# A change to a kernel

A Trainium2 kernel in Tile. Each change is traced through the code before it is run; then its result is given, and at the end why.

## The inputs

From the reference program:

~~~python
kernel_name = 'mk_conv_preact_d4_conv_nchw256_9e8b74'
~~~

The reference program's inputs, by name, type and shape:

~~~text
x: float32 [3, 256, 48, 48]
L0_conv_cv1_w: float32 [256, 256]
L0_conv_cv1_g: float32 [256]
L0_conv_cv1_b: float32 [256]
L0_conv_cv1_m: float32 [256]
L0_conv_cv1_v: float32 [256]
L0_conv_n1_g: float32 [2, 128]
L0_conv_n1_b: float32 [2, 128]
L0_conv_qkv_w: float32 [2, 384, 128]
L0_conv_qkv_b: float32 [2, 384]
L0_conv_proj_w: float32 [2, 128, 128]
L0_conv_proj_b: float32 [2, 128]
L0_conv_n2_g: float32 [2, 128]
L0_conv_n2_b: float32 [2, 128]
L0_conv_f1_w: float32 [2, 256, 128]
L0_conv_f1_b: float32 [2, 256]
L0_conv_f2_w: float32 [2, 128, 256]
L0_conv_f2_b: float32 [2, 128]
L0_conv_cv2_w: float32 [256, 512]
L0_conv_cv2_g: float32 [256]
L0_conv_cv2_b: float32 [256]
L0_conv_cv2_m: float32 [256]
L0_conv_cv2_v: float32 [256]
L1_conv_routing_ws: float32 [256, 8]
L1_conv_weight: float32 [8, 256, 256, 3, 3]
L2_conv_weight: float32 [256, 256, 3, 3]
L2_conv_bias: float32 [256]
L3_conv_norm_w: float32 [256]
L3_conv_norm_b: float32 [256]
L3_conv_in_proj_w: float32 [1024, 256]
L3_conv_conv_w: float32 [512, 1, 4]
L3_conv_conv_b: float32 [512]
L3_conv_x_proj_w: float32 [48, 512]
L3_conv_dt_proj_w: float32 [512, 16]
L3_conv_dt_proj_b: float32 [512]
L3_conv_A_log: float32 [512, 16]
L3_conv_D_param: float32 [512]
L3_conv_out_proj_w: float32 [256, 512]
~~~

## The kernel

This version passes the check below. Parts that the changes do not touch are left out, as marked.

~~~python
import numpy as np
from contextlib import ExitStack
import concourse.bass as bass
import concourse.tile as tile
from concourse import mybir
from concourse.masks import make_identity
from concourse._compat import with_exitstack
F32 = mybir.dt.float32
I32 = mybir.dt.int32
AF = mybir.ActivationFunctionType
ALU = mybir.AluOpType
AX = mybir.AxisListType
# ... lines 13 to 22 left out
CH = 384
# ... lines 24 to 84 left out
):
# ... lines 86 to 96 left out
        at = VEC_AT[name] + i
# ... lines 98 to 131 left out
    def norm_steps(views, mat, psum, tag, stats=None, known=None):
        n = len(views)
        mv = known
        if known is None:
            mv = small.tile([P, 2, 2], F32, name="mv")
        for i, view in enumerate(views if known is None else ()):
            if stats is None:
# ... lines 139 to 253 left out
        at = (0 if h == 0 else HR + 1) * PW
# ... lines 255 to 302 left out
    with ExitStack() as l0:
# ... lines 304 to 436 left out
        with ExitStack() as p2:
# ... lines 438 to 444 left out
            for i in range(NB):
# ... lines 446 to 502 left out
                def attention(kts):
# ... lines 504 to 535 left out
                    def sum_strip(old, src, z):
                        at = z * P % old.n
                        for h in range(HEADS):
                            nc.tensor.matmul(
                                old.den[h * HD : (h + 1) * HD, at : at + P], ones[:, :HD],
                                src[:, h, z * P : (z + 1) * P],
                                start=src is old.p and z == 0, stop=src is old.part and z == 3,
# ... lines 543 to 570 left out
                    def normalise(old):
# ... lines 572 to 613 left out
                    def plan_of(at):
# ... lines 615 to 619 left out
                        after_short = old is not None and old.groups < NT
                        last = at == len(jobs) - 1
                        if old:
# ... lines 623 to 628 left out
                            if not short:
                                put(15, normalise, old)
                        if after_short:
                            put(4, normalise, known[at - 2])
# ... lines 633 to 682 left out
                    for at, job in enumerate(jobs):
# ... lines 684 to 687 left out
                        for group in range(k.groups):
# ... lines 689 to 699 left out
                            if (g, c, group) in asides:
                                got = next(asides[g, c, group], None)
                                if got is not None:
# ... lines 703 to 729 left out
                    for z in waiting:
                        done = known[z]
                        normalise(done)
# ... lines 733 to 736 left out
                def attend_exact(g, kt):
                    for nt in range(NT):
                        q = queries(g, nt * P, P)
                        acc = psa.tile([P, 512], F32, name="acc")
                        for h in range(HEADS):
# ... lines 742 to 767 left out
                            for m0 in range(0, NT, 4):
                                k = min(4, NT - m0)
                                pt = one().rearrange("p (j n) -> p j n", j=4)
                                for j in range(k):
                                    nc.tensor.transpose(
                                        pt[:, j, :], pr[:, (m0 + j) * P : (m0 + j + 1) * P], ident
# ... lines 774 to 776 left out
                                for j in range(k):
                                    nc.tensor.matmul(
                                        acc[r, :P],
                                        vt[:, m0 + j, g * P + h * HD : g * P + (h + 1) * HD],
                                        ptb[:, j, :], start=m0 + j == 0, stop=m0 + j == NT - 1,
# ... lines 782 to 819 left out
                if i + 1 < NB:
                    next_wn, next_qkb = {}, {}
                    held = None
                    for b in ORDER:
                        for c in range(NCH):
                            f = hidden(b, c)
                            if held is not None:
# ... lines 827 to 863 left out
        def concatenated(b, c, yc, xc):
# ... lines 865 to 876 left out
            both = xs[b][:, :, c * CH : (c + 1) * CH]
            nc.gpsimd.tensor_tensor(both, both, xc, ALU.add)
# ... lines 879 to 896 left out
        for n, b in enumerate(ORDER):
            held = None
            for c in range(NCH):
                f = hidden(b, c)
                if held is not None:
# ... lines 902 to 938 left out
        at = 0
# ... lines 940 to 949 left out
    def w3_rooms():
        block = upools[0].tile([P, 6, 3, CT, 256], F32, name="u")
        block = block.rearrange("p a b c d -> p (a b c d)")
        w3v.update(divide(
            block, ("w3sb", P, (NW3,)), ("winx", P, (CT, DI * P)), ("taps", P, (DI, DCONV, P)), ("convc", P, (DI * DCONV,)),
            ("amat", P, (DI * DS,)), ("rep", P, (4, 32)), ("less", P, (2, P)), ("zero", P, (8,)),
            ("xn0", P, (CT, XH)), ("xn1", P, (CT, XH)), ("xi", P, (3, XH)),
            ("dtsb", DTR + 1, (DI * P,)),
        ))
        rooms["xn"] = [w3v["xn0"], w3v["xn1"]]
        pieces = [wst.tile([P, 3 * 256], F32, name="wconv") for _ in range(6)]
        halves = [t.rearrange("p (t n) -> p t n", t=2) for t in pieces]
        for name, got in zip(("xg", "sq", "ot"), (halves[:2], halves[2:3], halves[3:5])):
            rooms[name] = got
        rooms["dbc"] = [halves[5][:96, j, :] for j in range(2)]
    def w3_loads():
        nc.sync.dma_start(w3v["w3sb"], w3)
        nc.sync.dma_start(w3v["dtsb"], dtw)
        nc.sync.dma_start(w3v["winx"], w3x.rearrange("(t p) n -> p t n", p=P))
        nc.sync.dma_start(w3v["convc"], convw)
        nc.scalar.activation(w3v["amat"], v("A_log", 0, DI * DS), AF.Exp)
        nc.vector.tensor_scalar(w3v["amat"], w3v["amat"], -1.0, None, ALU.mult)
        for r in range(4):
            nc.vector.tensor_reduce(
                w3v["rep"][:, r, :], ident.rearrange("p (q d) -> p d q", d=32), AX.X, ALU.add
            )
        nc.vector.tensor_tensor(w3v["less"][:, 0, :], ident, mean2, ALU.subtract)
        nc.vector.tensor_scalar(w3v["less"][:, 1, :], mean2, -1.0, None, ALU.mult)
        nc.vector.memset(w3v["zero"], 0.0)
    def x2_rooms():
        block = xpools[2].tile([P, CT, N], F32, name="x2").rearrange("p a b -> p (a b)")
        for name, t in divide(
            block, ("u", P, (DI, CH)), ("dtu", P, (DI, CH)), ("dt", P, (DI, CH))
        ):
            rooms[name] = [t]
    def tap_matrices(m):
        for k in range(DCONV):
            at = m * DCONV + k
            nc.scalar.activation(
                w3v["taps"][:, m, k, :], ident, AF.Copy, scale=w3v["convc"][:, at : at + 1]
            )
    def x1_rooms():
        block = xpools[1].tile([P, CT, N], F32, name="x1").rearrange("p a b -> p (a b)")
        for name, t in divide(
            block, ("bc0", P, (4, CH)), ("bc1", P, (4, CH)), ("sz", P, (DI, CH))
        ):
            rooms[name] = [t]
    def w(name, at, n):
        a = W3_AT[name] + at
        return w3v["w3sb"][:, a : a + n]
    todo = [(b, c) for b in ORDER for c in range(NCH)]
    def fetch(at):
        k = chunks[at] = Chunk()
        k.at = at
        k.b, k.c = todo[at]
        k.before = chunks.get(at - 1)
        k.xg = room(k, "xg")
        nc.sync.dma_start(k.xg, xd[k.b][:, :, k.c * CH : (k.c + 1) * CH])
    class Chunk:
        pass
    whole = [psg.tile([P, 512], F32, name=f"ps_g{j}") for j in range(2)]
    bank = [t[:, :CH] for t in whole]
    def group_scale(k):
        sc, sh = norm3[k.b]
        for ct in range(CT):
            nc.scalar.activation(
                k.xg[:, ct, :], k.xg[:, ct, :], AF.Identity,
                bias=sh[:, ct : ct + 1], scale=sc[:, ct : ct + 1],
            )
    def less_mean(k):
        for to in range(CT):
            for ct in range(CT):
                nc.tensor.matmul(
                    bank[to], w3v["less"][:, int(to != ct), :], k.xg[:, ct, :],
                    start=ct == 0, stop=ct == CT - 1,
                )
    def square_mean(k):
        for ct in range(CT):
            nc.tensor.matmul(
                bank[1], mean2, k.sq[:, ct, :], start=ct == 0, stop=ct == CT - 1
            )
# ... lines 1031 to 1036 stand in the diff
        var = bank[1]
        nc.scalar.activation(var, var, AF.Ln, bias=epst)
        nc.scalar.activation(var, var, AF.Exp, scale=-0.5)
    def normalise(k):
        rs = bank[1].unsqueeze(1).broadcast_to([P, CT, CH])
        nc.vector.tensor_tensor(k.xg, k.xg, rs, ALU.mult)
    def tokens(k):
        xn = k.xn = room(k, "xn")
        if k.c == 0:
            nc.gpsimd.memset(xn[:, :, : DCONV - 1], 0.0)
        else:
            nc.scalar.copy(xn[:, :, : DCONV - 1], k.before.xn[:, :, CH:])
        for ct in range(CT):
            nc.scalar.activation(
                xn[:, ct, DCONV - 1 :], k.xg[:, ct, :], AF.Identity,
                bias=v("norm_b", ct), scale=v("norm_w", ct),
            )
    def project_x(k, m):
        for ct in range(CT):
            nc.tensor.matmul(
                whole[m % 2][:, :XH], w3v["winx"][:, ct, m * P : (m + 1) * P], k.xn[:, ct, :],
                start=ct == 0, stop=ct == CT - 1,
            )
    def take_x(k, m):
        nc.scalar.copy(w3v["xi"][:, m % 3, :], whole[m % 2][:, :XH])
    def taps(k, m):
        for tap in range(DCONV):
            nc.tensor.matmul(
                bank[m % 2], w3v["taps"][:, m, tap, :], w3v["xi"][:, m % 3, tap : tap + CH],
                start=tap == 0, stop=tap == DCONV - 1,
            )
    def take_u(k, m):
        if m == 0:
            k.u = room(k, "u")
        nc.scalar.activation(
            k.u[:, m, :], bank[m % 2], AF.Identity, bias=v("conv_b", m)
        )
    def silu(t):
        nc.scalar.activation(t, t, AF.Silu)
        exp_ln_tables()
    def project_u(k):
        for m in range(DI):
            nc.tensor.matmul(
                bank[0][:96], w("x", m * 96, 96), k.u[:, m, :],
                start=m == 0, stop=m == DI - 1,
            )
    def take_dbc(k):
        dbc = k.dbc = room(k, "dbc")
        nc.scalar.activation(
            dbc, bank[0][:96], AF.Identity, bias=ident[:96, DTR : DTR + 1]
        )
        bcd = dram.tile([2, DS, CH], F32, name="bcd")
        k.bc = []
        for j in range(2):
            nc.sync.dma_start(bcd[j], dbc[32 * (j + 1) : 32 * (j + 1) + DS, :])
            t = room(k, f"bc{j}")
            for i in range(4):
                src = bcd[j].rearrange("(g i) n -> i g n", i=4)[i : i + 1]
                nc.sync.dma_start(t[32 * i : 32 * i + 32], src.broadcast_to([32, 4, CH]))
            k.bc.append(t)
        k.dt = room(k, "dt")
        k.dtu = room(k, "dtu")
    def project_dt(k, m0):
        for j in range(2):
            m = m0 + j
            nc.tensor.matmul(
# ... lines 1103 to 1113 stand in the diff
            m, pdt = m0 + j, bank[j]
            nc.vector.scalar_tensor_tensor(pdt, pdt, 0.0, k.dt[:, m, :], ALU.max, ALU.add)
            nc.vector.tensor_tensor(k.dtu[:, m, :], pdt, k.u[:, m, :], ALU.mult)
    def keep_dt(k, m0):
        for j in range(2):
            nc.scalar.copy(k.dt[:, m0 + j, :], bank[j])
        if m0 == 0:
            k.dtd, k.dtud = {}, {}
        d = k.dtd[m0] = dram.tile([P, 2, CH], F32, name=f"dtd{m0}")
        nc.sync.dma_start(d, k.dt[:, m0 : m0 + 2, :])
        d = k.dtud[m0] = dram.tile([P // 2, 2, CH], F32, name=f"dtud{m0}")
        nc.sync.dma_start(d, k.dtu[P // 2 :, m0 : m0 + 2, :])
    def project_z(k, m, j):
        for ct in range(CT):
            nc.tensor.matmul(
                bank[j], w("in", ct * 512 + m * P, P), k.xn[:, ct, DCONV - 1 :],
                start=ct == 0, stop=ct == CT - 1,
            )
    def take_z(k, m, j):
        if m == 0:
            k.sz = room(k, "sz")
        nc.scalar.copy(k.sz[:, m, :], bank[j])
    def project_y(k, mo, lo=0, hi=DI):
        if lo == 0:
            nc.tensor.matmul(bank[mo], ident, k.ot[:, mo, :], start=True, stop=False)
        for m in range(lo, hi):
            nc.tensor.matmul(
                bank[mo], w("out", m * 256 + mo * P, P), k.sz[:, m, :],
                start=False, stop=m == DI - 1,
            )
    def residual(k):
        k.ot = room(k, "ot")
        nc.sync.dma_start(k.ot, xd[k.b][:, :, k.c * CH : (k.c + 1) * CH])
    def store(k, mo):
        nc.scalar.copy(k.ot[:, mo, :], bank[mo])
        nc.sync.dma_start(
            out[k.b, mo * P : (mo + 1) * P, k.c * CH : (k.c + 1) * CH], k.ot[:, mo, :]
# ... lines 1151 to 1163 stand in the diff
        (1, DONE, 1, lambda k: take_x(k, 1)),
        (1, DONE, 1, lambda k: taps(k, 0)),
        (1, LATE, 1, lambda k: taps(k, 1)),
        (2, DONE, 1, lambda k: take_u(k, 0)),
# ... lines 1168 to 1175 stand in the diff
        (5, MID, 1, lambda k: take_u(k, 3)),
        (7, LATE, 1, lambda k: silu(k.u)),
# ... lines 1178 to 1194 stand in the diff
        (7, PE_, -1, lambda k: project_y(k, 1)),
        (8, MID, -1, lambda k: store(k, 1)),
# ... lines 1197 to 1208 stand in the diff
            if (when, where) == (j, place) and 0 <= at + rel < len(todo):
                stage(chunks[at + rel])
    def early_preparation():
        while (2, 1) not in stored:
            yield
        fetch(0)
        x2_rooms()
        k = chunks[0]
        yield
        while 2 not in norm3:
            yield
        group_scale(k)
        yield
# ... lines 1222 to 1227 stand in the diff
        tap_matrices(1)
        yield
        inverse_root(k)
        yield
        normalise(k)
        tokens(k)
        fetch(1)
        yield
        for m0 in (0, 2):
            for m in (m0, m0 + 1):
                project_x(k, m)
            yield
            for m in (m0, m0 + 1):
                take_x(k, m)
            if m0 == 0:
                tap_matrices(2)
                tap_matrices(3)
            yield
            for m in (m0, m0 + 1):
                taps(k, m)
            yield
            take_u(k, m0)
            take_u(k, m0 + 1)
            if m0 == 0:
                yield
        nc.scalar.activation(k.u, k.u, AF.Silu)
        yield
# ... lines 1255 to 1260 stand in the diff
        k = chunks[0]
        while 1 not in norm3 or (1, 1) not in stored:
            yield
        x1_rooms()
        project_u(k)
        yield
        take_dbc(k)
        yield
# ... lines 1269 to 1275 stand in the diff
            keep_dt(k, m)
            yield
        for m in (0, 2):
            for j in range(2):
                project_z(k, m + j, j)
            yield
            for j in range(2):
                take_z(k, m + j, j)
            yield
    with ExitStack() as l1:
        upools[1] = l1.enter_context(tc.tile_pool(name="up1", bufs=1))
        tmp = l1.enter_context(tc.tile_pool(name="tmp", bufs=2))
        ps = l1.enter_context(tc.tile_pool(name="ps1", bufs=5, space=PSUM))
        pss = l1.enter_context(tc.tile_pool(name="ps1s", bufs=1, space=PSUM))
        def products(u, vt, m, i):
            pc = ps.tile([P, 512], F32, tag="c", name="ps_c")
            for ct in range(CT):
                for dy in range(3):
                    nc.tensor.matmul(
                        pc[:, :HN], u[:, i, dy, ct, m * P : (m + 1) * P],
                        vt[:, i, ct, dy * TW : dy * TW + HN],
                        start=ct == 0 and dy == 0, stop=ct == CT - 1 and dy == 2,
                    )
            between()
            return pc[:, :HN]
        def output(b, h, m, u, vt, bias):
            xj = xs[b][:, m, :].rearrange("p (j n) -> p j n", j=4)[:, :, h * HN : (h + 1) * HN]
            tt, stt = nc.vector.tensor_tensor, nc.vector.scalar_tensor_tensor
            sums = []
            for i, j in ((1, 3), (4, 5)):
                pa, pb = products(u, vt, m, i), products(u, vt, m, j)
                cb = tmp.tile([P, HN], F32, name="cb")
                nc.scalar.copy(cb, pb)
                add = tmp.tile([P, HN], F32, name=f"add{i}")
                tt(add, pa, cb, ALU.add)
                sub = tmp.tile([P, HN], F32, name=f"sub{i}")
                tt(sub, pa, cb, ALU.subtract)
                sums += [add, sub]
            p, q, r, s = sums
            for k, (minus, more, f) in enumerate(((p, r, 1.0), (q, s, 2.0), (p, r, 4.0), (q, s, 8.0))):
                if bias is None:
                    tt(xj[:, k], xj[:, k], minus, ALU.subtract)
                else:
                    stt(xj[:, k], xj[:, k], bias[:, m : m + 1], minus, ALU.add, ALU.subtract)
                stt(xj[:, k], more, f, xj[:, k], ALU.mult, ALU.add)
            for i, k, f in ((0, 0, 1.5), (2, 3, 6.0)):
                stt(xj[:, k], products(u, vt, m, i), f, xj[:, k], ALU.mult, ALU.add)
        units = [(layer, b) for layer in range(2) for b in ORDER]
        beside = {0: mixed(1, upools[1], True), 1: mixed(0, upools[0], True), 2: plain(upools[1])}
        halves = [(k, h) for k in range(len(units)) for h in range(2)]
        def moments(b):
            mv = small.tile([P, 2, 2], F32, name="mv")
            less = small.tile([P, CT], F32, name="lessm")
            waste = pad.tile([P, 4, CT * (HR + 2) * PW + 2], F32, name="xpad")
            waste = waste.rearrange("p j n -> p (j n)")[:, :N]
            for ct in range(CT):
                nc.scalar.activation(
                    waste, xs[b][:, ct, :], AF.Identity, scale=1.0 / N,
                    accum_out=mv[:, ct, 0:1],
                )
                nc.scalar.activation(
                    less[:, ct : ct + 1], mv[:, ct, 0:1], AF.Identity, scale=-1.0 / HW
                )
                nc.scalar.activation(
                    waste, xs[b][:, ct, :], AF.Square, bias=less[:, ct : ct + 1],
                    scale=1.0 / HW, accum_out=mv[:, ct, 1:2],
                )
            return mv
        def next_norm(layer, b):
            last = layer and b == ORDER[-1]
            known = None if last else moments(b)
            for _ in range(9):
                yield
            _, sc, sh = yield from group_norm_steps(b, pss, "s", known=known)
            if layer == 0:
                norms[b] = sixth(sc, sh)
            else:
                keep = const.tile([P, 2, CT], F32, name=f"norm3{b}")
                nc.vector.tensor_copy(keep[:, 0, :], sc)
                nc.vector.tensor_copy(keep[:, 1, :], sh)
# ... lines 1356 to 1386 left out
        for n, (k, h) in enumerate(halves):
# ... lines 1388 to 1394 left out
            for m in range(2):
# ... lines 1396 to 1398 left out
                if m == 0 and behind is not None:
# ... lines 1400 to 1415 left out
    with ExitStack() as l3:
# ... lines 1417 to 1549 left out
        for s, (at, m, h) in enumerate(steps):
            if m == 0 and h == 1 and at + 2 <= last:
                fetch(at + 2)
            for part in range(8):
# ... lines 1554 to 1563 left out
                if part % 4 == 0:
                    run(at, j, BEGIN)
                if part % 4 == 1:
                    run(at, j, MID)
                if part % 4 == 2:
                    run(at, j, DONE)
                if h == 1 and part == 7 and s >= 3:
                    gate(*steps[s - 3][:2])
                if part % 4 == 3:
                    run(at, j, LATE)
                if part == 3:
                    run(at, j, PE_)
# ... lines 1576 to 1579 left out
            run(at, 4 * m + 2 * h + 1, PE_)
# ... lines 1581 to 1596 left out
def keep_order(tc, listed, mark):
# ... lines 1598 to 1601 left out
    before = {}
    start = next(i for i in reversed(range(len(listed))) if listed[i] is mark)
# ... lines 1604 to 1617 left out
        before[e] = ins.name
# ... lines 1619 to 1686 left out
~~~

## The check

Each version is built for the chip and then run in the instruction-level simulator with its race detector on. The run must end, and the outputs must be finite and agree with the reference within bounds. A version can fail by a data race, a semaphore race, a deadlock, NaN or inf, wrong values, a read of memory that it has not written, or a refusal by the build. The simulator fills memory that was never written with NaN and refuses most reads of bytes that still belong to an earlier tile. Tile gives a tile its slot at its first write; tiles of one tag take their slots in the order in which the code first writes them, while other ready work may be reordered; a deadlock over slots is found when the kernel is built.

## Change 1, to the kernel above

~~~diff
--- before.py
+++ after.py
@@ -1031,6 +1031,7 @@
     def centre(k):
         for ct in range(CT):
             nc.scalar.copy(k.xg[:, ct, :], bank[ct])
+    def squares(k):
         k.sq = room(k, "sq")
         nc.scalar.activation(k.sq, k.xg, AF.Square)
     def inverse_root(k):
@@ -1103,11 +1104,14 @@
                 bank[j], w3v["dtsb"][:, m * P : (m + 1) * P], k.dbc[: DTR + 1, :],
                 start=True, stop=True,
             )
-    def softplus(k, m0):
-        both = k.dt[:, m0 : m0 + 2, :]
+    def take_abs(k, m0):
         for j in range(2):
             nc.scalar.activation(k.dt[:, m0 + j, :], bank[j], AF.Abs)
+    def exp_of(k, m0):
+        both = k.dt[:, m0 : m0 + 2, :]
         nc.scalar.activation(both, both, AF.Exp, scale=-1.0)
+    def log_of(k, m0):
+        both = k.dt[:, m0 : m0 + 2, :]
         nc.scalar.activation(both, both, AF.Ln, bias=1.0)
     def take_dt(k, m0):
         for j in range(2):
@@ -1151,13 +1155,14 @@
         )
     BEGIN, MID, DONE, LATE, PE_ = range(5)
     plan = [
-        (12, MID, 2, group_scale),
-        (12, PE_, 2, less_mean),
-        (13, LATE, 2, centre),
-        (13, PE_, 2, square_mean),
-        (14, MID, 2, inverse_root),
-        (15, MID, 2, normalise),
-        (15, LATE, 2, tokens),
+        (11, DONE, 2, group_scale),
+        (12, BEGIN, 2, less_mean),
+        (12, LATE, 2, centre),
+        (13, BEGIN, 2, squares),
+        (13, BEGIN, 2, square_mean),
+        (13, LATE, 2, inverse_root),
+        (14, MID, 2, normalise),
+        (14, LATE, 2, tokens),
         (0, PE_, 1, lambda k: project_x(k, 0)),
         (0, PE_, 1, lambda k: project_x(k, 1)),
         (1, MID, 1, lambda k: take_x(k, 0)),
@@ -1168,8 +1173,8 @@
         (2, DONE, 1, lambda k: project_x(k, 2)),
         (2, LATE, 1, lambda k: take_u(k, 1)),
         (2, LATE, 1, lambda k: project_x(k, 3)),
-        (3, LATE, 1, lambda k: take_x(k, 2)),
-        (3, LATE, 1, lambda k: taps(k, 2)),
+        (3, DONE, 1, lambda k: take_x(k, 2)),
+        (3, DONE, 1, lambda k: taps(k, 2)),
         (4, BEGIN, 1, lambda k: take_x(k, 3)),
         (4, BEGIN, 1, lambda k: taps(k, 3)),
         (4, DONE, 1, lambda k: take_u(k, 2)),
@@ -1178,17 +1183,19 @@
         (8, BEGIN, 1, project_u),
         (8, LATE, 1, take_dbc),
         (8, PE_, 1, lambda k: project_dt(k, 0)),
-        (9, LATE, 1, lambda k: softplus(k, 0)),
-        (10, DONE, 1, lambda k: take_dt(k, 0)),
-        (10, LATE, 1, lambda k: keep_dt(k, 0)),
-        (10, PE_, 1, lambda k: project_dt(k, 2)),
-        (11, LATE, 1, lambda k: softplus(k, 2)),
-        (12, MID, 1, lambda k: take_dt(k, 2)),
-        (12, DONE, 1, lambda k: keep_dt(k, 2)),
+        (9, MID, 1, lambda k: take_abs(k, 0)),
+        (9, DONE, 1, lambda k: exp_of(k, 0)),
+        (9, LATE, 1, lambda k: log_of(k, 0)),
+        (10, BEGIN, 1, lambda k: take_dt(k, 0)),
+        (10, MID, 1, lambda k: keep_dt(k, 0)),
+        (10, MID, 1, lambda k: project_dt(k, 2)),
+        (10, LATE, 1, lambda k: take_abs(k, 2)),
+        (11, BEGIN, 1, lambda k: exp_of(k, 2)),
+        (11, MID, 1, lambda k: log_of(k, 2)),
+        (11, LATE, 1, lambda k: take_dt(k, 2)),
+        (12, BEGIN, 1, lambda k: keep_dt(k, 2)),
     ]
     after = [
-        (0, MID, 0, lambda k: k.at and take_z(k, 2, 0)),
-        (0, MID, 0, lambda k: k.at and take_z(k, 3, 1)),
         (2, MID, -1, residual),
         (5, BEGIN, -1, lambda k: project_y(k, 0)),
         (6, MID, -1, lambda k: store(k, 0)),
@@ -1197,12 +1204,14 @@
     ]
     last_of_all = [(3, LATE, 0, lambda k: silu(k.sz))]
     gating = [
-        (13, PE_, 1, lambda k: project_z(k, 0, 0)),
-        (14, DONE, 1, lambda k: take_z(k, 0, 0)),
-        (14, PE_, 1, lambda k: project_z(k, 1, 0)),
-        (15, MID, 1, lambda k: take_z(k, 1, 0)),
-        (15, PE_, 1, lambda k: project_z(k, 2, 0)),
-        (15, PE_, 1, lambda k: project_z(k, 3, 1)),
+        (13, BEGIN, 1, lambda k: project_z(k, 0, 0)),
+        (13, PE_, 1, lambda k: project_z(k, 1, 0)),
+        (13, LATE, 1, lambda k: take_z(k, 0, 0)),
+        (14, DONE, 1, lambda k: take_z(k, 1, 0)),
+        (14, DONE, 1, lambda k: project_z(k, 2, 0)),
+        (14, PE_, 1, lambda k: project_z(k, 3, 1)),
+        (15, MID, 1, lambda k: take_z(k, 2, 0)),
+        (15, DONE, 1, lambda k: take_z(k, 3, 1)),
     ]
     def run(at, j, place):
         for when, where, rel, stage in after + plan + gating + last_of_all:
@@ -1222,6 +1231,7 @@
         less_mean(k)
         yield
         centre(k)
+        squares(k)
         tap_matrices(0)
         yield
         square_mean(k)
@@ -1255,6 +1265,8 @@
         k = chunks[1]
         for stage in (group_scale, less_mean, centre, square_mean, inverse_root, normalise):
             stage(k)
+            if stage is centre:
+                squares(k)
             yield
         tokens(k)
         yield
@@ -1269,7 +1281,9 @@
         for m in (0, 2):
             project_dt(k, m)
             yield
-            softplus(k, m)
+            take_abs(k, m)
+            exp_of(k, m)
+            log_of(k, m)
             yield
             take_dt(k, m)
             yield
~~~

### Trace

1. Hunks, in diff order.
- `centre` is split. `squares` now holds `k.sq = room(k, "sq")` and the Square activation.
- `softplus` is split into `take_abs`, `exp_of` and `log_of`, all on `k.dt[:, m0:m0+2]`. `take_abs` reads `bank[0]` and `bank[1]`.
- `plan`, norm chain (rel 2): `group_scale` to 11 DONE, `less_mean` to 12 BEGIN, `centre` to 12 LATE, `squares` and `square_mean` to 13 BEGIN, `inverse_root` to 13 LATE, `normalise` to 14 MID, `tokens` to 14 LATE.
- `take_x(2)` and `taps(2)` move from 3 LATE to 3 DONE.
- dt chain (rel 1): it now runs from 9 MID to 12 BEGIN, ending in `keep_dt(k, 2)`.
- `after` loses the two `take_z` entries. `gating` now spans 13 BEGIN to 15 DONE and takes all four z blocks.
- The early generators call the split functions in sequence.
- No new pool tag, shape or semaphore. The contended objects are the two PSUM tiles `whole[0]` and `whole[1]`, seen as `bank[0]` and `bank[1]`.

2. Order of places. The main loop runs BEGIN at `part % 4 == 0`, then MID, DONE and LATE. PE_ follows at `part == 3`, or after the part loop for odd j. So within each j the order is BEGIN, MID, DONE, LATE, PE_. Inside one place, `for when, where, rel, stage in after + plan + gating + last_of_all` gives list order: `after`, then `plan` top to bottom, then `gating`.

3. Split functions: is any name read before it is set? `k.sq` is set in `squares`, listed ahead of `square_mean` at the same (13, BEGIN). The early path calls `squares(k)` right after `centre(k)` for chunk 0. For chunk 1 it does so through `if stage is centre`. `both` is rebuilt in both `exp_of` and `log_of`. Every reader has its writer.

4. Banks for j = 0 to 8, with chunk `at + 1` as k.
- 0 PE_: `project_x` fills banks 0 and 1.
- 1 MID and DONE take them; `taps(0)` goes to bank 0 at DONE and `taps(1)` to bank 1 at LATE.
- 2 DONE: `take_u(0)`, then `project_x(2)` in bank 0. 2 LATE: `take_u(1)`, then `project_x(3)` in bank 1.
- 3 DONE: `take_x(2)`, `taps(2)` in bank 0. 4 BEGIN: `take_x(3)`, `taps(3)` in bank 1. 4 DONE: `take_u(2)`.
- 5 BEGIN: `project_y(0)` in bank 0; 5 MID `take_u(3)` empties bank 1. 6 MID stores bank 0.
- 7 PE_: `project_y(1)` in bank 1. 8 BEGIN: `project_u` in bank 0. 8 MID stores bank 1; 8 LATE `take_dbc` reads bank 0.
Each bank is read before its next writer, so the earlier `taps(2)` is harmless.

5. Banks for j = 8 PE_ to 11. `project_dt(0)` fills both banks. `take_abs(0)` is at 9 MID, exp at DONE, ln at LATE. 10 BEGIN `take_dt(0)` forms max(pdt, 0) + dt in place in the bank. At 10 MID the list has `keep_dt(0)` before `project_dt(2)`, so the copy `nc.scalar.copy(k.dt[:, m0 + j, :], bank[j])` comes before the overwrite. `take_abs(2)` follows at 10 LATE, exp and ln at 11 BEGIN and MID, and `take_dt(2)` at 11 LATE. After 11 LATE the finished dt of blocks m = 2 and 3 exists only in banks 0 and 1; `k.dt[:, 2:4]` still holds the ln term.

6. j = 12 BEGIN. Which of the two entries runs first? `(12, BEGIN, 2, less_mean)` is the second entry of `plan`; `(12, BEGIN, 1, lambda k: keep_dt(k, 2))` is its last. `less_mean(chunks[at + 2])` therefore goes first. For `to` = 0 and 1 it issues `matmul(bank[to], ..., start=ct == 0, ...)`. The Trainium skill's PSUM page says the first matmul of a group overwrites what it addresses. Both banks, all 384 columns and 128 partitions, now hold centred x of chunk at + 2. Only then does `keep_dt` copy `bank[j]` into `k.dt[:, 2 + j, :]` and send it to `dtd2`.

7. Could dependency tracking save it? Tile follows the program's own order. It makes the matmul wait for `take_dt`'s reads, and the copy wait for the matmul. That is fully ordered, so no race is reported, but the wrong producer feeds the copy. The earlier plan had `keep_dt(k, 2)` at 12 DONE and `less_mean` at 12 PE_, so this inversion is new.

8. Does it occur for real chunks? Both guards are `0 <= at + rel < len(todo)`. The `x2` block holds 3 × 4 × 384 = 4608 columns in 2·N, so N is at least 2304. With CH = 384 that gives about six chunks per b, and at least b = 0, 1, 2. At at = 0, chunk 2 clobbers the dt of chunk 1, blocks 2 and 3. A middle trip does the same. Only the trip where at + 2 is past the end escapes. Chunk 0 is safe, since its `keep_dt` is in the early generator.

9. What becomes of such a dt? `k.dtu` was already formed correctly in `take_dt`. `k.dt` is the step size, which should be positive (softplus). Now it is a group-scaled, mean-removed activation of either sign and order one. `amat` is -exp(A_log), so a negative dt makes a decay exp(dt·A) above 1. The scan lines are left out. Under the evident recurrence, the exponents sum over a chunk of 384 tokens and over some 2304 tokens of one b. With |A| = 1 and unit values the random walk has a standard deviation near 48; with a larger |A| it is hundreds. Across 256 channels and all states, fp32's limit near e^88 is very likely passed. Inf follows, then inf·0 or inf − inf gives NaN.

10. Remaining places: the norm chain. `centre` at 12 LATE reads both banks. At 13 BEGIN, `square_mean` uses bank 1 and `project_z(0, 0)` bank 0. 13 LATE: `inverse_root` on bank 1 and `take_z(0)` on bank 0. 13 PE_: `project_z(1, 0)`. 14 MID `normalise` reads bank 1; 14 DONE `take_z(1)` precedes `project_z(2, 0)`. 14 PE_ `project_z(3, 1)` comes after `normalise`. 15 MID and DONE take both, before 0 PE_. These hold.

11. `tokens(at + 2)` at 14 LATE writes an xn room while `project_z(3)` still reads chunk at + 1's. `rooms["xn"]` has two entries, so these differ. How `sz` is roomed in the main phase is left out. `project_y(at - 1)` already reads its `sz` at j = 5 and 7, after the present chunk's was written, which implies two rooms. The moved `take_z` at 13 to 15 is later than that reader.

12. Weighing. The certain fault is step 6: on every schedule `keep_dt(k, 2)` copies `less_mean` output. Nothing suggests a build refusal, race or deadlock. Half of the step sizes from chunk 1 on become signed numbers. The forecast is growth to inf or NaN in the scan; finite but wrong values are the next likeliest outcome.

Verdict before the run: it produces NaN or inf (chance of passing: 3 in 100).

### Result

The version produced NaN or inf.

~~~text
NonfiniteError: hs_15067 has 437 nonfinite elements, 42.67578125%
~~~

## Trying a fix

Step 6 found this fault: at (12, BEGIN) `less_mean` overwrites both banks before `keep_dt(k, 2)` copies them. The message's `hs_15067`, with 437 nonfinite elements at 42.67578125%, implies 1024 elements; it is likely scan state grown from those wrong steps, though its lines are left out.

~~~diff
--- before.py
+++ after.py
@@ -1157,4 +1157,5 @@
     plan = [
         (11, DONE, 2, group_scale),
+        (12, BEGIN, 1, lambda k: keep_dt(k, 2)),
         (12, BEGIN, 2, less_mean),
         (12, LATE, 2, centre),
@@ -1194,5 +1195,4 @@
         (11, MID, 1, lambda k: log_of(k, 2)),
         (11, LATE, 1, lambda k: take_dt(k, 2)),
-        (12, BEGIN, 1, lambda k: keep_dt(k, 2)),
     ]
     after = [
~~~

List order now runs `keep_dt(k, 2)` before `less_mean` at (12, BEGIN), so the finished dt leaves both banks first and the matmuls wait for its reads. The places stay those of the change, and no tile or space is added. `centre` still reads at 12 LATE. The remaining risk is an earlier writer of `k.dt` or `k.dtu` meeting a left-out reader or a shared room, which the first fault could have hidden. A pass is likely. Chance of passing: 88 in 100.

The patched version passed the check.

The run confirms that copying both banks out before `less_mean` starts removes the nonfinite values in the simulator; the patched version was not run on a chip. It does not show the route from the wrong steps to `hs_15067`, which rests on left-out lines, as the try's "likely" allows. The patch cures the fault and keeps every place of the change. Only the matmuls' wait for the copies is added, and correctness needs it. Moving `less_mean` to (12, MID), still ahead of `centre`, would be another mend.

## Why change 1 failed

Within one place `run` follows list order, so a stage that copies an old value out of a bank must be listed before one that starts a new group over it. The list order rests on the code, and by the Trainium skill's PSUM page a group's first matmul overwrites the addressed elements, so a chip would be harmed too. Before the change, 12 DONE for `keep_dt(k, 2)` and 12 PE_ for `less_mean` kept them apart.

The trace in hindsight. The verdict before the run was right. Step 6 decided it, on step 5's fact that the finished values exist only in the banks. Step 12's "Half of the step sizes from chunk 1 on" is too wide: at the trip where at + 2 equals `len(todo)`, `less_mean` is skipped and `keep_dt` copies good data, so the last chunk escapes, as step 8 had said. Step 9's growth to inf rests on left-out scan lines and assumed magnitudes; the result supports nonfinite values but not that route. Step 11's "implies two rooms" for `sz` also rests on left-out lines. The patched version keeps `tokens` at 14 LATE and the moved `take_z` entries, and its pass shows no harm in the simulator from those moves or in the bank walk of steps 4 and 10; it does not show how many rooms `sz` has.

To carry over. When stages of a table-driven pipeline are moved onto the same place, read the list order within that place. For each PSUM bank, check that the last stage reading a value runs before the first stage that starts a new matmul group over it.
